# A change to a kernel

A Trainium2 kernel in raw Bass. Each change is traced through the code before it is run; then its result is given, and at the end why.

## The inputs

From the reference program:

~~~python
kernel_name = 'mk_perceiver_d1_seqx_r4_c2b384'
~~~

The reference program's inputs, by name, type and shape:

~~~text
x: float32 [32, 32, 256]
ctx_1024: float32 [32, 257, 256]
L0_xattn_Wq: float32 [256, 256]
L0_xattn_bq: float32 [256]
L0_xattn_Wk: float32 [256, 256]
L0_xattn_bk: float32 [256]
L0_xattn_Wv: float32 [256, 256]
L0_xattn_bv: float32 [256]
L0_attn_Wq: float32 [256, 1024]
L0_attn_Wk: float32 [256, 1024]
L0_attn_Wv: float32 [256, 1024]
L0_attn_Wo: float32 [1024, 256]
L0_attn_W_feat: float32 [64, 128]
L0_ffn_w1: float32 [1024, 256]
L0_ffn_w2: float32 [256, 1024]
~~~

## The kernel

This version passes the check below. Parts that the changes do not touch are left out, as marked.

~~~python
from contextlib import ExitStack
import concourse.bass as bass
import numpy as np
from concourse import mybir
F32 = mybir.dt.float32
F32R = mybir.dt.float32r
BF16 = mybir.dt.bfloat16
ALU = mybir.AluOpType
ACT = mybir.ActivationFunctionType
AX = mybir.AxisListType
P = 128
B, T, D = 32, 32, 256
L = 257
NG = B * T // P
BG = P // T
DC = D // P
H, HD, NF = 16, 64, 128
E = H * HD
PAIRS = H // 2
HALF = NG // 2
TOK = HALF * P
VW = HD + 1
HID = 4 * D
HC = HID // P
LN_EPS, DEN_EPS, Q_EPS = 1e-5, 1e-6, 1e-5
ROUND = 12582912.0
CB = 3
def build(nc, x, ctx, ctxT, xWq, bq, xWk, bk, xWvT, bv, aWq, aWk, aWv, aWo, Wf, w1T, w2T,
          ident_d, mask_d, seq_d, out):
    with ExitStack() as stack:
        def sem(name):
            return stack.enter_context(nc.semaphore(name))
        def bank(name, shape, dt=F32):
            return stack.enter_context(nc.psum_tensor(name, shape, dt))
# ... lines 35 to 37 left out
            def __init__(self, at):
                self.at = at
            def take(self, name, shape, dt=F32):
                t = nc.alloc_sbuf_tensor_at(name, shape, dt, offset=self.at)
                self.at += (int(np.prod(shape[1:])) * size[dt] + 31) // 32 * 32
                return t
# ... lines 44 to 49 left out
        w2q = keep.take("w2q", [P, HC, D], BF16)
        ident = keep.take("ident", [P, P])
# ... lines 52 to 55 left out
        ones = keep.take("ones", [P, P])
# ... lines 57 to 63 left out
        sm = keep.take("sm", [P, 8, NG])
        wsum = keep.take("wsum", [P, 8])
# ... lines 66 to 72 left out
        wv_hi = keep_v.take("wv_hi", [P, DC, E], F32R)
        wv_lo = keep_v.take("wv_lo", [P, DC, E], F32R)
# ... lines 75 to 79 left out
        z = Region(ctx_at)
        y = z.take("y", [P, NG, E])
        wo = z.take("wo", [P, HC, D])
        work_at = max(end_ctx, z.at)
        z = Region(work_at)
        wv_raw = z.take("wv_raw", [P, DC, E])
        w1_raw = z.take("w1_raw", [P, DC, HID])
        w2_raw = w1_raw
        xwq = z.take("xwq", [P, DC, D])
        xwk = z.take("xwk", [P, DC, D])
        xwv = z.take("xwv", [P, DC, D])
        bvb = z.take("bvb", [P, D])
        m_hi = z.take("m_hi", [P, DC, D], F32R)
        m_lo = z.take("m_lo", [P, DC, D], F32R)
        xwv_hi = z.take("xwv_hi", [P, DC, D], F32R)
        xwv_lo = z.take("xwv_lo", [P, DC, D], F32R)
        v1b = z.take("v1b", [P, D + 2])
        xn = z.take("xn", [P, HALF, D])
        xT_hi = z.take("xT_hi", [P, DC, TOK], F32R)
        xT_lo = z.take("xT_lo", [P, DC, TOK], F32R)
        qkT = [z.take(f"qkT{i}", [P, DC, TOK]) for i in range(2)]
        prob = [z.take(f"prob{i}", [P, L + 3]) for i in range(2)]
        plast = [z.take(f"plast{i}", [P, BG]) for i in range(2)]
        pT = z.take("pT", [P, 2, P])
        pTl = z.take("pTl", [P, P])
        cl = z.take("cl", [P, NG, D])
        av = z.take("av", [P, D])
        avT_hi = z.take("avT_hi", [P, DC, P], F32R)
        avT_lo = z.take("avT_lo", [P, DC, P], F32R)
        xn2 = [z.take(f"xn2_{i}", [P, D]) for i in range(2)]
        z2 = Region(work_at)
        X = [[[z2.take(f"X{h}{t}{hd}", [P, TOK]) for hd in range(2)] for t in range(2)] for h in range(2)]
# ... lines 112 to 124 left out
        top = max(z.at, z2.at, z3.at)
        assert top <= nc.sbuf_usable_end, (top, nc.sbuf_usable_end)
        b0, b1, b2, b3 = (bank(f"b{i}", [P, 512]) for i in range(4))
        b45 = bank("b45", [P, 2, 512])
        b67 = bank("b67", [P, 2, 512])
        b4, b5, b6, b7 = b45[:, 0, :], b45[:, 1, :], b67[:, 0, :], b67[:, 1, :]
        ld_x = [sem(f"ld_x{i}") for i in range(2)]
        ld_c, ld_small, ld_wv, ld_xwv, ld_w1, ld_w2, ld_qk, ld_wo, ld_cl = (
            sem(n) for n in ("ld_consts", "ld_small", "ld_wv", "ld_xwv", "ld_w1", "ld_w2",
                             "ld_qk", "ld_wo", "ld_cl"))
        ld_cT = [sem(f"ld_cT{i}") for i in range(CB)]
        ld_cn = [sem(f"ld_cn{i}") for i in range(CB)]
        stored = [sem(f"stored{i}") for i in range(2)]
        dve_step = sem("dve_step")
        setup_mm, setup_cp, setup_pool, setup_dve = (sem(n) for n in ("setup_mm", "setup_cp", "setup_pool", "setup_dve"))
        split1, w_sum, w_bc, w_scale, w_quant = (
            sem(n) for n in ("split1", "w_sum", "w_bc", "w_scale", "w_quant"))
        ln_var = [sem(f"ln_var{i}") for i in range(3)]
        ln_rstd = [sem(f"ln_rstd{i}") for i in range(3)]
        ln_out = [sem(f"ln_out{i}") for i in range(3)]
        t_sum = sem("t_sum")
        xT_mm, xT_h, xT_l = sem("xT_mm"), sem("xT_h"), sem("xT_l")
        qk_mm, qk_cp = sem("qk_mm"), sem("qk_cp")
        sc_mm, sc_bias, sc_exp, pl_cp = sem("sc_mm"), sem("sc_bias"), sem("sc_exp"), sem("pl_cp")
        pT_mm, pT_cp, pTl_cp = sem("pT_mm"), sem("pT_cp"), sem("pTl_cp")
        av_mm, av_cp, avT_mm, avT_h, avT_l = (sem(n) for n in ("av_mm", "av_cp", "avT_mm", "avT_h", "avT_l"))
# ... lines 151 to 166 left out
        def _(sp):
            def load_ctx(g):
                if g >= CB:
                    sp.wait_ge(sc_mm, g - CB + 1)
                sp.dma_start(cT[g % CB][:], ctxT[:, BG * g:BG * (g + 1), :].rearrange(
                    "(c p) b k -> p c b k", p=P)).then_inc(ld_cT[g % CB], 16)
                if g >= CB:
                    sp.wait_ge(av_mm, g - CB + 1)
                sp.dma_start(cn[g % CB][:], ctx[BG * g:BG * (g + 1), 0:2 * P, :].rearrange(
                    "b (p c) d -> p b c d", c=2)).then_inc(ld_cn[g % CB], 16)
            def load_pair(p):
                for t, w in enumerate((aWq, aWk)):
                    sp.dma_start(wp_raw[:, t], w.rearrange("(c p) n -> p c n", p=P)[:, :, bass.ds(p * P, P)]
                                 ).then_inc(ld_qk, 16)
            for h in range(2):
                sp.dma_start(res[:, HALF * h:HALF * (h + 1), :], x.rearrange("(g p) d -> p g d", p=P)[
                    :, HALF * h:HALF * (h + 1), :]).then_inc(ld_x[h], 16)
            sp.dma_start(xwq[:], xWq.rearrange("(c p) d -> p c d", p=P)).then_inc(ld_small, 16)
            sp.dma_start(xwk[:], xWk.rearrange("(c p) d -> p c d", p=P)).then_inc(ld_small, 16)
            sp.dma_start(bqk[:, 0, :], bq).then_inc(ld_small, 16)
            sp.dma_start(bqk[:, 1, :], bk).then_inc(ld_small, 16)
            sp.dma_start(ident[:], ident_d).then_inc(ld_c, 16)
            sp.dma_start(mask[:], mask_d).then_inc(ld_c, 16)
            sp.dma_start(seq_of[:], seq_d).then_inc(ld_c, 16)
            sp.dma_start(feat[0][0:HD, :], Wf).then_inc(ld_c, 16)
            sp.dma_start(feat[1][HD:P, :], Wf).then_inc(ld_c, 16)
            load_ctx(0)
            sp.dma_start(cl[0:BG, :, :], ctx[:, 2 * P, :].rearrange("(g b) d -> b g d", b=BG)).then_inc(ld_cl, 16)
            sp.dma_start(xwv[:], xWvT.rearrange("(c p) d -> p c d", p=P)).then_inc(ld_xwv, 16)
            sp.dma_start(bvb[:], bv.rearrange("(a d) -> a d", a=1).broadcast_to([P, D])).then_inc(ld_xwv, 16)
            load_ctx(1)
            sp.dma_start(wv_raw[:], aWv.rearrange("(c p) n -> p c n", p=P)).then_inc(ld_wv, 16)
            load_ctx(2)
            sp.dma_start(w1_raw[:], w1T.rearrange("(c p) n -> p c n", p=P)).then_inc(ld_w1, 16)
            load_ctx(3)
            load_ctx(4)
            load_ctx(5)
            load_ctx(6)
            load_ctx(7)
            sp.wait_ge(w_quant, 1)
            sp.dma_start(w2_raw[:].rearrange("p c n -> p (c n)").rearrange("p (c n) -> p c n", c=HC),
                         w2T.rearrange("(c p) n -> p c n", p=P)).then_inc(ld_w2, 16)
            load_pair(0)
            sp.wait_ge(av_mm, NG)
            sp.dma_start(wo[:], aWo.rearrange("(c p) n -> p c n", p=P)).then_inc(ld_wo, 16)
            with sp.Fori(1, PAIRS) as p:
                sp.wait_ge(w_split, p * 4)
                load_pair(p)
            outv = out.rearrange("(g p) d -> g p d", p=P)
            for g in range(NG):
                sp.wait_ge(fin_r, g + 1)
                sp.dma_start(outv[g], fin[g % 2][:]).then_inc(stored[g % 2], 16)
            for s in stored:
                sp.wait_ge(s, 16 * NG // 2)
        @block.gpsimd
        def _(pool):
            nc.gpsimd.memset(ones[:], 1.0).then_inc(setup_pool, 1)
            nc.gpsimd.memset(va[:, :, :, HD:VW], 1.0).then_inc(setup_pool, 1)
            pool.wait_ge(setup_dve, 1)
            for h in range(2):
                pool.wait_ge(ln_var[0], h + 1)
                nc.gpsimd.tensor_tensor(lnr[:, 0, HALF * h:HALF * (h + 1)], lnv[:, 0, HALF * h:HALF * (h + 1)],
                                        mh[:, 0:HALF], ALU.pow).then_inc(ln_rstd[0], 1)
            def add_bias(g):
                pool.wait_ge(ln_out[0], g + 1)
                if g == 0:
                    pool.wait_ge(ld_xwv, 32)
                nc.gpsimd.tensor_tensor(res[:, g, :], res[:, g, :], bvb[:], ALU.add).then_inc(setup_pool, 1)
            def rstd(n, g):
                pool.wait_ge(ln_var[n], g + 1)
                nc.gpsimd.tensor_tensor(lnr[:, n, g:g + 1], lnv[:, n, g:g + 1], mh[:, 0:1],
                                        ALU.pow).then_inc(ln_rstd[n], 1)
            add_bias(0)
            pool.wait_ge(ld_xwv, 32)
            nc.gpsimd.tensor_copy(xwv_hi[:], xwv[:]).then_inc(split1, 1)
            pool.wait_ge(split1, 1)
            nc.gpsimd.tensor_tensor(xwv_lo[:], xwv[:], xwv_hi[:].bitcast(F32), ALU.subtract).then_inc(split1, 1)
            add_bias(1)
            pool.wait_ge(ld_wv, 16)
            nc.gpsimd.tensor_copy(wv_hi[:], wv_raw[:]).then_inc(split1, 1)
            pool.wait_ge(split1, 3)
            nc.gpsimd.tensor_tensor(wv_lo[:], wv_raw[:], wv_hi[:].bitcast(F32), ALU.subtract).then_inc(split1, 1)
            for g in range(NG):
                if g + 2 < NG:
                    add_bias(g + 2)
                rstd(1, g)
            def split_pair(p, waits):
                if waits is not None:
                    pool.wait_ge(a_mm, waits)
                pool.wait_ge(ld_qk, p * 32 + 32)
                ones_c = ones[:].rearrange("p (c n) -> p c n", c=1).broadcast_to([P, DC, P])
                for t in range(2):
                    nc.gpsimd.tensor_tensor(wp_hi[:, t], wp_raw[:, t], ones_c, ALU.mult).then_inc(w_split, 1)
                for t in range(2):
                    pool.wait_ge(w_split, p * 4 + 1 + t)
                    nc.gpsimd.tensor_tensor(wp_lo[:, t], wp_raw[:, t], wp_hi[:, t].bitcast(F32),
                                            ALU.subtract).then_inc(w_split, 1)
            split_pair(0, None)
            with pool.Fori(1, PAIRS) as p:
                split_pair(p, p * 4)
            def round_a(g):
                pool.wait_ge(a_scale, g + 1)
                if g >= 1:
                    pool.wait_ge(aq_r, g)
                nc.gpsimd.tensor_scalar(xr3[:], xn3[:], qsc[:, 2, g:g + 1], ROUND, ALU.mult, ALU.add).then_inc(ar_r, 1)
            def round_h(g):
                pool.wait_ge(h_scale, g + 1)
                if g >= 1:
                    pool.wait_ge(hq_r, g)
                nc.gpsimd.tensor_scalar(hr[:], hid[g % 2][:], qsc[:, 6, g:g + 1], ROUND, ALU.mult,
                                        ALU.add).then_inc(hr_r, 1)
            for i in range(NG + 2):
                if 0 <= i - 2 < NG:
# ... lines 280 to 284 left out
        def _(act):
            def copy(dst, src):
                return nc.scalar.activation(dst, src, ACT.Copy)
            def xT(g):
                act.wait_ge(xT_mm, g + 1)
                if g == HALF:
                    act.wait_ge(qk_mm, 2)
                copy(xT_hi[:, :, (g % HALF) * P:(g % HALF + 1) * P], (b6, b7)[g % 2][:, 0:D].rearrange(
                    "p (c n) -> p c n", c=DC)).then_inc(xT_h, 1)
            def qk(h):
                for c in range(DC):
                    act.wait_ge(qk_mm, 2 * h + c + 1)
                    if h == 0 and c == 0:
                        act.wait_ge(setup_cp, 4)
                    nc.scalar.activation(qkT[h][:, c, :], (b0, b2)[c][:], ACT.Identity,
                                         bias=bqk[:, 2, c:c + 1]).then_inc(qk_cp, 1)
            def exp(g):
                act.wait_ge(sc_bias, g + 1)
                if g >= 2:
                    act.wait_ge(pT_mm, g - 1)
                    act.wait_ge(pl_cp, g - 1)
                nc.scalar.activation(prob[g % 2][:, 0:L], b1[:, 0:L], ACT.Exp, bias=sm[:, 2, g:g + 1],
                                     accum_out=sm[:, 3, g:g + 1]).then_inc(sc_exp, 1)
            def pTc(g):
                act.wait_ge(pT_mm, g + 1)
                if g >= 1:
                    act.wait_ge(av_mm, g)
                copy(pT[:], b3[:, 0:2 * P]).then_inc(pT_cp, 1)
            def avT(g):
                act.wait_ge(avT_mm, g + 1)
                if g >= 1:
                    act.wait_ge(wv_mm, g)
                copy(avT_hi[:], b5[:, 0:D]).then_inc(avT_h, 1)
            def nT(g):
                act.wait_ge(nT_mm, g + 1)
                copy(nT_hi[:, :, g * P:(g + 1) * P], b7[:, 0:D]).then_inc(nT_h, 1)
            def vcopy(g, hh):
                act.wait_ge(v_mm, 2 * g + hh + 1)
                if g == 0:
                    act.wait_ge(setup_pool, 2)
                copy(va[:, g, hh * 8:hh * 8 + 8, 0:HD], (b2[:], b6)[hh].rearrange("p (h d) -> p h d", d=HD)
                     ).then_inc(v_cp, 1)
            def weight_sum(n, raw, junk_out, load):
                act.wait_ge(load, 16)
                nc.scalar.activation(junk_out, raw, ACT.Abs, accum_out=wsum[:, n:n + 1]).then_inc(w_sum, 1)
            for h in range(2):
                for g in range(HALF * h, HALF * (h + 1)):
                    xT(g)
                qk(h)
            for i in range(NG + 4):
                if 0 <= i - 4 < NG:
                    nT(i - 4)
                if 0 <= i - 2 < NG:
                    avT(i - 2)
                if i < NG:
                    exp(i)
                if 0 <= i - 4 < NG:
                    vcopy(i - 4, 0)
                if 0 <= i - 1 < NG:
                    pTc(i - 1)
                if 0 <= i - 4 < NG:
                    vcopy(i - 4, 1)
                if i == 4:
                    weight_sum(0, w1_raw[:], w1q[:], ld_w1)
                if i == 10:
                    weight_sum(1, w2_raw[:], w2q[:].rearrange("p c n -> p (c n)").rearrange(
                        "p (c n) -> p c n", c=DC), ld_w2)
            def squares(s, h, war):
                for t in range(2):
                    act.wait_ge(a_mm, s * 2 + 1 + t)
                    if t == 0 and war is not None:
                        act.wait_ge(f_mm, war)
                    for hd in range(2):
                        o = HD * (1 - hd)
                        nc.scalar.activation(X[h][t][hd][o:o + HD, :], (b0, b1)[t][HD * hd:HD * hd + HD, :],
                                             ACT.Square).then_inc(x_sq, 1)
            def features(s, h, war):
                if war is not None:
                    act.wait_ge(s_mm, war)
                for k in range(4):
                    act.wait_ge(f_mm, s * 4 + 1 + k)
                    nc.scalar.activation(phi[h][k % 2][k // 2][:], (b2, b3)[k % 2][:], ACT.Exp).then_inc(f_exp, 1)
            act.wait_ge(split1, 4)
            squares(0, 0, None)
            squares(1, 1, None)
            features(0, 0, None)
            with act.Fori(1, PAIRS) as p:
                squares(p * 2, 0, p * 8 - 4)
                features(p * 2 - 1, 1, p * 2 - 1)
# ... lines 374 to 376 left out
            def yTc(g):
                act.wait_ge(yT_mm, 2 * g + 1)
                if g >= 2:
                    act.wait_ge(o_mm, g - 1)
                copy(yT[g % 2][:, 0:4, :], b0[:]).then_inc(yT_a, 1)
            def cast_a(g):
                act.wait_ge(ar_r, g + 1)
                if g >= 1:
                    act.wait_ge(aqT_mm, g)
                nc.scalar.activation(aq[:], xr3[:], ACT.Copy, bias=-ROUND).then_inc(aq_r, 1)
            def aqTc(g):
                act.wait_ge(aqT_mm, g + 1)
                if g >= 1:
                    act.wait_ge(h_mm, 2 * g)
                copy(aqT[:], b3[:].bitcast(BF16)[:, 0:D]).then_inc(aqT_cp, 1)
# ... lines 392 to 399 left out
            def cast_h(g):
                act.wait_ge(hr_r, g + 1)
                if g >= 1:
                    act.wait_ge(hqT_mm, g)
                nc.scalar.activation(hq[:], hr[:], ACT.Copy, bias=-ROUND).then_inc(hq_r, 1)
            def hqTc(g):
                act.wait_ge(hqT_mm, g + 1)
                if g >= 1:
                    act.wait_ge(f2_mm, g)
                copy(hqT[:], b6.bitcast(BF16)).then_inc(hqT_cp, 1)
# ... lines 410 to 424 left out
        def _(dve):
            count = [0]
            def link(ins):
                count[0] += 1
                ins.then_inc(dve_step, 1)
                dve.wait_ge(dve_step, count[0])
            def mark(ins):
                count[0] += 1
                ins.then_inc(dve_step, 1)
            def settle():
                dve.wait_ge(dve_step, count[0])
            def stats(n, g0, g1):
                for g in range(g0, g1):
                    mark(nc.vector.bn_stats(lns[:, n, g, :], res[:, g, :]))
                settle()
                for g in range(g0, g1):
                    mark(nc.vector.bn_aggr(lnm[:, n, g, :], lns[:, n, g, :]))
                settle()
                nc.vector.tensor_scalar(lnv[:, n, g0:g1], lnm[:, n, g0:g1, 1], LN_EPS, None,
                                        ALU.add).then_inc(ln_var[n], 1)
            def normalise(dst, n, g):
                dve.wait_ge(ln_rstd[n], g // HALF + 1 if n == 0 else g + 1)
                return nc.vector.tensor_scalar(dst, res[:, g, :], lnm[:, n, g, 0:1], lnr[:, n, g:g + 1],
                                               ALU.subtract, ALU.mult)
            def x_norm(g):
                if g >= HALF:
                    dve.wait_ge(xT_mm, g - HALF + 1)
                    dve.wait_ge(t_sum, g - HALF + 1)
                normalise(xn[:, g % HALF, :], 0, g).then_inc(ln_out[0], 1)
            def xT(g):
                dve.wait_ge(xT_h, g + 1)
                if g == HALF:
                    dve.wait_ge(qk_mm, 2)
                at = slice((g % HALF) * P, (g % HALF + 1) * P)
                nc.vector.tensor_tensor(xT_lo[:, :, at], (b6, b7)[g % 2][:, 0:D].rearrange("p (c n) -> p c n", c=DC),
                                        xT_hi[:, :, at].bitcast(F32), ALU.subtract).then_inc(xT_l, 1)
            def t_dot(g):
                dve.wait_ge(ln_out[0], g + 1)
                if g >= 1:
                    dve.wait_ge(t_sum, g)
                nc.vector.tensor_tensor_reduce(av[:], xn[:, g % HALF, :], v1b[:, 0:D], 1.0, 0.0, ALU.mult,
                                               ALU.add, sm[:, 6, g:g + 1]).then_inc(t_sum, 1)
            nc.vector.memset(mh[:], -0.5).then_inc(setup_dve, 1)
            nc.vector.memset(feat[0][HD:P, :], -0.5).then_inc(setup_dve, 1)
            nc.vector.memset(feat[1][0:HD, :], -0.5).then_inc(setup_dve, 1)
            dve.wait_ge(ld_x[0], 16)
            stats(0, 0, HALF)
# ... lines 472 to 475 left out
            dve.wait_ge(ld_c, 80)
            nc.vector.tensor_copy(identb[:], ident[:]).then_inc(setup_cp, 1)
            dve.wait_ge(setup_mm, 1)
            nc.vector.tensor_copy(m_hi[:], b4.rearrange("p (c d) -> p c d", c=DC)).then_inc(setup_cp, 1)
            dve.wait_ge(setup_cp, 2)
            nc.vector.tensor_tensor(m_lo[:], b4.rearrange("p (c d) -> p c d", c=DC), m_hi[:].bitcast(F32),
                                    ALU.subtract).then_inc(setup_cp, 1)
            dve.wait_ge(setup_mm, 2)
            nc.vector.tensor_copy(bqk[:, 2, :], b5[:, 260:260 + 2 * DC].rearrange("p (c t) -> p c t", c=DC)[:, :, 0]
                                  ).then_inc(setup_cp, 1)
            nc.vector.tensor_copy(v1b[:], b5[:, 0:D + 2]).then_inc(setup_cp, 1)
            for g in range(HALF):
                xT(g)
            dve.wait_ge(setup_cp, 5)
            for g in range(HALF):
                t_dot(g)
            for g in range(HALF, NG):
                x_norm(g)
            for g in range(HALF, NG):
                xT(g)
            for g in range(HALF, NG):
                t_dot(g)
            dve.wait_ge(t_sum, NG)
            link(nc.vector.tensor_scalar(sm[:, 5, :], sm[:, 6, :], v1b[:, D:D + 1], None, ALU.add))
            def pTlc(g):
                dve.wait_ge(pT_cp, g + 1)
                if g >= 1:
                    dve.wait_ge(av_mm, g)
                nc.vector.tensor_copy(pTl[0:BG, :], b3[0:BG, 2 * P:3 * P]).then_inc(pTl_cp, 1)
            def avT(g):
                dve.wait_ge(avT_h, g + 1)
                if g >= 1:
                    dve.wait_ge(wv_mm, g)
                nc.vector.tensor_tensor(avT_lo[:], b5[:, 0:D], avT_hi[:].bitcast(F32),
                                        ALU.subtract).then_inc(avT_l, 1)
            def softmax_bias(g):
                dve.wait_ge(sc_mm, g + 1)
                link(nc.vector.tensor_reduce(sm[:, 0, g:g + 1], b1[:, 0:L], AX.X, ALU.max))
                link(nc.vector.tensor_tensor(sm[:, 1, g:g + 1], sm[:, 0, g:g + 1], sm[:, 5, g:g + 1], ALU.add))
                nc.vector.tensor_tensor(sm[:, 2, g:g + 1], sm[:, 5, g:g + 1], sm[:, 1, g:g + 1],
                                        ALU.subtract).then_inc(sc_bias, 1)
            def avc(g):
                dve.wait_ge(av_mm, g + 1)
                if g >= 1:
                    dve.wait_ge(avT_mm, g)
                nc.vector.tensor_scalar(av[:], b4[:, 0:D], sm[:, 4, g:g + 1], None, ALU.mult).then_inc(av_cp, 1)
            def x1(g):
                dve.wait_ge(wv_mm, g + 1)
                dve.wait_ge(setup_pool, 3 + g)
                nc.vector.tensor_tensor(res[:, g, :], b0[:, 0:D], res[:, g, :], ALU.add).then_inc(x1_cp, 1)
            def x2_norm(g):
                if g >= 2:
                    dve.wait_ge(nT_mm, g - 1)
                normalise(xn2[g % 2][:], 1, g).then_inc(ln_out[1], 1)
            def nT(g):
                dve.wait_ge(nT_h, g + 1)
                nc.vector.tensor_tensor(nT_lo[:, :, g * P:(g + 1) * P], b7[:, 0:D].rearrange("p (c n) -> p c n", c=DC),
                                        nT_hi[:, :, g * P:(g + 1) * P].bitcast(F32), ALU.subtract).then_inc(nT_l, 1)
            def plastc(g):
                dve.wait_ge(sc_exp, g + 1)
                if g >= 2:
                    dve.wait_ge(pT_mm, g - 1)
                nc.vector.tensor_scalar(plast[g % 2][:], seq_of[:], prob[g % 2][:, L - 1:L], None,
                                        ALU.mult).then_inc(pl_cp, 1)
                mark(nc.vector.reciprocal(sm[:, 4, g:g + 1], sm[:, 3, g:g + 1]))
            def weight_scale(n):
                dve.wait_ge(w_bc, n + 1)
                nc.vector.tensor_scalar(wsum[:, 2 + n:3 + n], b5[:, 510:511], 1.0 / (D * HID), Q_EPS,
                                        ALU.mult, ALU.max).then_inc(w_scale, 1)
            def quantise_w(n, raw, dst):
                dve.wait_ge(w_scale, n + 1)
                mark(nc.vector.tensor_scalar(wsum[:, 4:5], wsum[:, 2 + n:3 + n], 0.5, None, ALU.mult))
                link(nc.vector.tensor_scalar(wsum[:, 5:6], wsum[:, 2 + n:3 + n], -0.5, None, ALU.mult))
                link(nc.vector.tensor_scalar(dst, raw, wsum[:, 5:6], None, ALU.is_lt))
                nc.vector.scalar_tensor_tensor(out=dst, in0=raw, scalar=wsum[:, 4:5], in1=dst,
                                               op0=ALU.is_gt, op1=ALU.subtract).then_inc(w_quant, 1)
            for i in range(NG + 5):
                if i == 5 or i == 11:
                    weight_scale(0 if i == 5 else 1)
                if 0 <= i - 2 < NG:
                    settle()
                    avc(i - 2)
                if 0 <= i - 4 < NG:
                    nT(i - 4)
                if i < NG:
                    softmax_bias(i)
                if 0 <= i - 2 < NG:
                    avT(i - 2)
                if i < NG:
                    plastc(i)
                if 0 <= i - 2 < NG:
                    x1(i - 2)
                if 0 <= i - 1 < NG:
                    pTlc(i - 1)
                if 0 <= i - 2 < NG:
                    dve.wait_ge(x1_cp, i - 1)
                    stats(1, i - 2, i - 1)
                    x2_norm(i - 2)
                if i == 5:
                    quantise_w(0, w1_raw[:].rearrange("p c n -> p (c n)"), w1q[:].rearrange("p c n -> p (c n)"))
                if i == 11:
                    quantise_w(1, w2_raw[:].rearrange("p c n -> p (c n)"), w2q[:].rearrange("p c n -> p (c n)"))
            def copies(s, h, war):
                for t in range(2):
                    dve.wait_ge(x_sq, s * 4 + 2 + 2 * t)
                    if t == 0 and war is not None:
                        dve.wait_ge(f_mm, war)
                    for hd in range(2):
                        o = HD * hd
                        nc.vector.tensor_copy(X[h][t][hd][o:o + HD, :], (b0, b1)[t][o:o + HD, :]).then_inc(x_cp, 1)
            def masked(s, h):
                dve.wait_ge(s_mm, s + 1)
                mb = mask[:].rearrange("p (a n) -> p a n", a=1).broadcast_to([P, 2 * HALF, P])
                nc.vector.tensor_tensor(smk[h][:].rearrange("p a (g n) -> p (a g) n", n=P),
                                        b45[:].rearrange("p a (g n) -> p (a g) n", n=P), mb,
                                        ALU.mult).then_inc(s_mask, 1)
            def outputs(s, h, pair):
                dve.wait_ge(n_mm, s + 1)
# ... lines 594 to 617 left out
            def yTc(g):
                dve.wait_ge(yT_mm, 2 * g + 2)
                if g >= 2:
                    dve.wait_ge(o_mm, g - 1)
                nc.vector.tensor_copy(yT[g % 2][:, 4:8, :].rearrange("p c n -> p (c n)"), b1[:]).then_inc(yT_d, 1)
            def x2(g):
                dve.wait_ge(o_mm, g + 1)
                nc.vector.tensor_tensor(res[:, g, :], b2[:, 0:D], res[:, g, :], ALU.add).then_inc(x2_cp, 1)
                dve.wait_ge(x2_cp, g + 1)
                stats(2, g, g + 1)
            def scales(k, n, g, ready):
                link(nc.vector.tensor_scalar(qsc[:, k + 1, g:g + 1], qsc[:, k, g:g + 1], Q_EPS, 1.0 / 127.0,
                                             ALU.max, ALU.mult))
                nc.vector.reciprocal(qsc[:, k + 2, g:g + 1], qsc[:, k + 1, g:g + 1]).then_inc(ready, 1)
                nc.vector.tensor_scalar(qsc[:, k + 3, g:g + 1], qsc[:, k + 1, g:g + 1], wsum[:, 2 + n:3 + n],
                                        None, ALU.mult).then_inc(out_scale[n], 1)
            def quant_a(g):
                if g >= 1:
                    dve.wait_ge(ar_r, g)
                normalise(xn3[:], 2, g).then_inc(ln_out[2], 1)
                dve.wait_ge(ln_out[2], g + 1)
                link(nc.vector.tensor_reduce(qsc[:, 0, g:g + 1], xn3[:], AX.X, ALU.max, apply_absolute_value=True))
                scales(0, 0, g, a_scale)
            def quant_h(g):
                dve.wait_ge(h_act, 2 * g + 2)
                link(nc.vector.tensor_reduce(qsc[:, 4, g:g + 1], hid[g % 2][:], AX.X, ALU.max,
                                             apply_absolute_value=True))
                scales(4, 1, g, h_scale)
            def final(g):
                dve.wait_ge(f2_mm, g + 1)
                dve.wait_ge(out_scale[1], g + 1)
                if g >= 2:
                    dve.wait_ge(stored[g % 2], 16 * (g // 2))
                nc.vector.scalar_tensor_tensor(out=fin[g % 2][:], in0=b7[:, 0:D], scalar=qsc[:, 7, g:g + 1],
                                               in1=res[:, g, :], op0=ALU.mult, op1=ALU.add).then_inc(fin_r, 1)
# ... lines 653 to 665 left out
        def _(pe):
            def three(acc, l_hi, l_lo, r_hi, r_lo, first, last):
                pe.matmul(acc, l_hi, r_lo, start=first, stop=False)
                pe.matmul(acc, l_lo, r_hi, start=False, stop=False)
                return pe.matmul(acc, l_hi, r_hi, start=False, stop=last)
# ... lines 671 to 686 left out
            mm.then_inc(setup_mm, 1)
            def xT(g):
                pe.wait_ge(ln_out[0], g + 1)
                if g == 0:
                    pe.wait_ge(ld_c, 80)
                if g >= 2:
                    pe.wait_ge(xT_l, g - 1)
                for c in range(DC):
                    mm = pe.transpose((b6, b7)[g % 2][:, c * P:(c + 1) * P], xn[:, g % HALF, c * P:(c + 1) * P], ident[:])
                mm.then_inc(xT_mm, 1)
            def qk(h):
                pe.wait_ge(xT_l, HALF * (h + 1))
                if h == 0:
                    pe.wait_ge(setup_cp, 3)
                for m in range(DC):
                    if h == 1:
                        pe.wait_ge(qk_cp, m + 1)
                    for c in range(DC):
                        mm = three((b0, b2)[m][:], m_hi[:, c, m * P:(m + 1) * P], m_lo[:, c, m * P:(m + 1) * P],
                                   xT_hi[:, c, :], xT_lo[:, c, :], c == 0, c == DC - 1)
                    mm.then_inc(qk_mm, 1)
            def scores(g):
                if g == 0:
                    pe.wait_ge(qk_cp, 4)
                pe.wait_ge(ld_cT[g % CB], 16 * (g // CB + 1))
                if g >= 1:
                    pe.wait_ge(sc_exp, g)
                for c in range(DC):
                    for b in range(BG):
                        at = (g % HALF) * P + T * b
                        mm = pe.matmul(b1[T * b:T * (b + 1), 0:L], qkT[g // HALF][:, c, at:at + T],
                                       cT[g % CB][:, c, b, :], start=(c == 0), stop=(c == DC - 1))
                mm.then_inc(sc_mm, 1)
            def pTt(g):
                pe.wait_ge(pl_cp, g + 1)
                if g >= 1:
                    pe.wait_ge(pTl_cp, g)
                for c in range(2):
                    pe.transpose(b3[:, c * P:(c + 1) * P], prob[g % 2][:, c:2 * P:2], ident[:])
                pe.transpose(b3[0:BG, 2 * P:3 * P], plast[g % 2][:], ident[:]).then_inc(pT_mm, 1)
            def avm(g):
                pe.wait_ge(pT_cp, g + 1)
                pe.wait_ge(pTl_cp, g + 1)
                pe.wait_ge(ld_cn[g % CB], 16 * (g // CB + 1))
                if g == 0:
                    pe.wait_ge(ld_cl, 16)
                if g >= 1:
                    pe.wait_ge(av_cp, g)
                pe.matmul(b4[:, 0:D], pTl[0:BG, :], cl[0:BG, g, :], start=True, stop=False, skip_group_check=True)
                for c in range(2):
                    for b in range(BG):
                        mm = pe.matmul(b4[T * b:T * (b + 1), 0:D], pT[:, c, T * b:T * (b + 1)],
                                       cn[g % CB][:, b, c, :], start=False, stop=(c == 1), skip_group_check=True)
                mm.then_inc(av_mm, 1)
            def avTt(g):
                pe.wait_ge(av_cp, g + 1)
                if g == 0:
                    pe.wait_ge(setup_cp, 5)
                if g >= 1:
                    pe.wait_ge(avT_l, g)
                if g == 3:
                    pe.wait_ge(w_scale, 1)
                for c in range(DC):
                    mm = pe.transpose(b5[:, c * P:(c + 1) * P], av[:, c * P:(c + 1) * P], ident[:])
                mm.then_inc(avT_mm, 1)
            def wv(g):
                pe.wait_ge(avT_l, g + 1)
                if g == 0:
                    pe.wait_ge(split1, 2)
                if g >= 1:
                    pe.wait_ge(x1_cp, g)
                for c in range(DC):
                    mm = three(b0[:, 0:D], avT_hi[:, c, :], avT_lo[:, c, :], xwv_hi[:, c, :], xwv_lo[:, c, :],
                               c == 0, c == DC - 1)
                mm.then_inc(wv_mm, 1)
            def nT(g):
                pe.wait_ge(ln_out[1], g + 1)
                if g >= 1:
                    pe.wait_ge(nT_l, g)
                for c in range(DC):
                    mm = pe.transpose(b7[:, c * P:(c + 1) * P], xn2[g % 2][:, c * P:(c + 1) * P], ident[:])
                mm.then_inc(nT_mm, 1)
            def values(g, hh):
                pe.wait_ge(nT_l, g + 1)
                if g == 0:
                    pe.wait_ge(split1, 4)
                if g >= 1:
                    pe.wait_ge(v_cp, 2 * g + hh - 1)
                for c in range(DC):
                    mm = three((b2[:], b6)[hh], nT_hi[:, c, g * P:(g + 1) * P], nT_lo[:, c, g * P:(g + 1) * P],
                               wv_hi[:, c, 512 * hh:512 * (hh + 1)], wv_lo[:, c, 512 * hh:512 * (hh + 1)],
                               c == 0, c == DC - 1)
                mm.then_inc(v_mm, 1)
            def weight_scale(n):
                pe.wait_ge(w_sum, n + 1)
                pe.matmul(b5[:, 510:512], ones[:], wsum[:, n:n + 1].broadcast_to([P, 2]), start=True,
                          stop=True).then_inc(w_bc, 1)
            for h in range(2):
                for g in range(HALF * h, HALF * (h + 1)):
                    xT(g)
                qk(h)
            for i in range(NG + 4):
                if i < NG:
                    scores(i)
                if 0 <= i - 2 < NG:
                    avTt(i - 2)
                if 0 <= i - 4 < NG:
                    values(i - 4, 0)
                if 0 <= i - 2 < NG:
                    wv(i - 2)
                if 0 <= i - 1 < NG:
                    pTt(i - 1)
                if 0 <= i - 4 < NG:
                    values(i - 4, 1)
                if 0 <= i - 1 < NG:
                    avm(i - 1)
                if 0 <= i - 3 < NG:
                    nT(i - 3)
                if i == 4:
                    weight_scale(0)
                if i == 10:
                    weight_scale(1)
            def project(s, h):
                for t in range(2):
                    for c in range(DC):
                        mm = three((b0, b1)[t][:], wp_hi[:, t, c, :], wp_lo[:, t, c, :],
                                   nT_hi[:, c, TOK * h:TOK * (h + 1)], nT_lo[:, c, TOK * h:TOK * (h + 1)],
                                   c == 0, c == DC - 1)
                    mm.then_inc(a_mm, 1)
            def exponents(s, h, first=False):
                pe.wait_ge(x_cp, s * 4 + 4)
                pe.wait_ge(x_sq, s * 4 + 4)
                for k in range(4):
                    if not (first and k < 2):
                        pe.wait_ge(f_exp, s * 4 + k - 1)
                    pe.matmul((b2, b3)[k % 2][:], feat[k // 2][:], X[h][k % 2][k // 2][:], start=True,
                              stop=True).then_inc(f_mm, 1)
            def attention(s, h, first=False):
                pe.wait_ge(f_exp, s * 4 + 4)
# ... lines 826 to 885 left out
            def aqTt(g):
                pe.wait_ge(aq_r, g + 1)
                if g >= 1:
                    pe.wait_ge(aqT_cp, g)
                for c in range(DC):
                    mm = pe.transpose(b3[:].bitcast(BF16)[:, c * P:(c + 1) * P], aq[:, c * P:(c + 1) * P], identb[:])
                mm.then_inc(aqT_mm, 1)
# ... lines 893 to 931 left out
def kernel(**inputs):
# ... lines 933 to 950 left out
    for name, v in data.items():
        v = np.ascontiguousarray(v)
        arrays[f"in_{name}"] = v
        args[name] = nc.dram_tensor(f"in_{name}", v.shape, F32, kind="ExternalInput").ap()
    args["out"] = nc.dram_tensor("out", (B * T, D), F32, kind="ExternalOutput").ap()
# ... lines 956 to 959 left out
~~~

## The check

Each version is built for the chip and then run in the instruction-level simulator with its race detector on. The run must end, and the outputs must be finite and agree with the reference within bounds. A version can fail by a data race, a semaphore race, a deadlock, NaN or inf, wrong values, a read of memory that it has not written, or a refusal by the build. The simulator fills memory that was never written with NaN and refuses most reads of bytes that still belong to an earlier tile. The race detector takes semaphore waits and drains, with what follows from them, as order. Queue order serves between TensorE's matmuls and transposes, except in the row-tile case below; on another engine it does not order a compute instruction's write after an earlier compute instruction's read, whatever the distance. It also counts as data races, when nothing orders them, two engines on one PSUM bank and 32-partition quadrant, reads included; two matmuls from different row tiles of one tiling mode into one bank and quadrant; and two Pool instructions in which different Q7 cores both read or both write the same 16 partitions, the cores being counted from each operand's start partition. A wait on an engine's compute instruction covers its earlier compute instructions. Most reads of SBUF or PSUM bytes last written under another tensor's name are refused, padding included.

## Change 1, to the kernel above

~~~diff
--- before.py
+++ after.py
@@ -83,8 +83,6 @@
         work_at = max(end_ctx, z.at)
         z = Region(work_at)
         wv_raw = z.take("wv_raw", [P, DC, E])
-        w1_raw = z.take("w1_raw", [P, DC, HID])
-        w2_raw = w1_raw
         xwq = z.take("xwq", [P, DC, D])
         xwk = z.take("xwk", [P, DC, D])
         xwv = z.take("xwv", [P, DC, D])
@@ -95,6 +93,9 @@
         xwv_lo = z.take("xwv_lo", [P, DC, D], F32R)
         v1b = z.take("v1b", [P, D + 2])
         xn = z.take("xn", [P, HALF, D])
+        zw = Region(z.at)
+        w1_raw = zw.take("w1_raw", [P, DC, HID])
+        w2_raw = zw.take("w2_raw", [P, HC, D])
         xT_hi = z.take("xT_hi", [P, DC, TOK], F32R)
         xT_lo = z.take("xT_lo", [P, DC, TOK], F32R)
         qkT = [z.take(f"qkT{i}", [P, DC, TOK]) for i in range(2)]
@@ -102,6 +103,7 @@
         plast = [z.take(f"plast{i}", [P, BG]) for i in range(2)]
         pT = z.take("pT", [P, 2, P])
         pTl = z.take("pTl", [P, P])
+        assert z.at >= zw.at
         cl = z.take("cl", [P, NG, D])
         av = z.take("av", [P, D])
         avT_hi = z.take("avT_hi", [P, DC, P], F32R)
@@ -128,6 +130,10 @@
         b45 = bank("b45", [P, 2, 512])
         b67 = bank("b67", [P, 2, 512])
         b4, b5, b6, b7 = b45[:, 0, :], b45[:, 1, :], b67[:, 0, :], b67[:, 1, :]
+        def xT_bank(g):
+            return b7 if g in (1, 3) else b6
+        def qk_bank(h, c):
+            return ((b0, b2), (b2, b6))[h][c][:, :]
         ld_x = [sem(f"ld_x{i}") for i in range(2)]
         ld_c, ld_small, ld_wv, ld_xwv, ld_w1, ld_w2, ld_qk, ld_wo, ld_cl = (
             sem(n) for n in ("ld_consts", "ld_small", "ld_wv", "ld_xwv", "ld_w1", "ld_w2",
@@ -137,6 +143,7 @@
         stored = [sem(f"stored{i}") for i in range(2)]
         dve_step = sem("dve_step")
         setup_mm, setup_cp, setup_pool, setup_dve = (sem(n) for n in ("setup_mm", "setup_cp", "setup_pool", "setup_dve"))
+        wv_split = sem("wv_split")
         split1, w_sum, w_bc, w_scale, w_quant = (
             sem(n) for n in ("split1", "w_sum", "w_bc", "w_scale", "w_quant"))
         ln_var = [sem(f"ln_var{i}") for i in range(3)]
@@ -195,17 +202,13 @@
             sp.dma_start(xwv[:], xWvT.rearrange("(c p) d -> p c d", p=P)).then_inc(ld_xwv, 16)
             sp.dma_start(bvb[:], bv.rearrange("(a d) -> a d", a=1).broadcast_to([P, D])).then_inc(ld_xwv, 16)
             load_ctx(1)
+            load_ctx(2)
             sp.dma_start(wv_raw[:], aWv.rearrange("(c p) n -> p c n", p=P)).then_inc(ld_wv, 16)
-            load_ctx(2)
+            for g in range(3, NG):
+                load_ctx(g)
+            sp.wait_ge(sc_mm, NG)
             sp.dma_start(w1_raw[:], w1T.rearrange("(c p) n -> p c n", p=P)).then_inc(ld_w1, 16)
-            load_ctx(3)
-            load_ctx(4)
-            load_ctx(5)
-            load_ctx(6)
-            load_ctx(7)
-            sp.wait_ge(w_quant, 1)
-            sp.dma_start(w2_raw[:].rearrange("p c n -> p (c n)").rearrange("p (c n) -> p c n", c=HC),
-                         w2T.rearrange("(c p) n -> p c n", p=P)).then_inc(ld_w2, 16)
+            sp.dma_start(w2_raw[:], w2T.rearrange("(c p) n -> p c n", p=P)).then_inc(ld_w2, 16)
             load_pair(0)
             sp.wait_ge(av_mm, NG)
             sp.dma_start(wo[:], aWo.rearrange("(c p) n -> p c n", p=P)).then_inc(ld_wo, 16)
@@ -242,10 +245,6 @@
             pool.wait_ge(split1, 1)
             nc.gpsimd.tensor_tensor(xwv_lo[:], xwv[:], xwv_hi[:].bitcast(F32), ALU.subtract).then_inc(split1, 1)
             add_bias(1)
-            pool.wait_ge(ld_wv, 16)
-            nc.gpsimd.tensor_copy(wv_hi[:], wv_raw[:]).then_inc(split1, 1)
-            pool.wait_ge(split1, 3)
-            nc.gpsimd.tensor_tensor(wv_lo[:], wv_raw[:], wv_hi[:].bitcast(F32), ALU.subtract).then_inc(split1, 1)
             for g in range(NG):
                 if g + 2 < NG:
                     add_bias(g + 2)
@@ -289,14 +288,14 @@
                 act.wait_ge(xT_mm, g + 1)
                 if g == HALF:
                     act.wait_ge(qk_mm, 2)
-                copy(xT_hi[:, :, (g % HALF) * P:(g % HALF + 1) * P], (b6, b7)[g % 2][:, 0:D].rearrange(
+                copy(xT_hi[:, :, (g % HALF) * P:(g % HALF + 1) * P], xT_bank(g)[:, 0:D].rearrange(
                     "p (c n) -> p c n", c=DC)).then_inc(xT_h, 1)
             def qk(h):
                 for c in range(DC):
                     act.wait_ge(qk_mm, 2 * h + c + 1)
                     if h == 0 and c == 0:
                         act.wait_ge(setup_cp, 4)
-                    nc.scalar.activation(qkT[h][:, c, :], (b0, b2)[c][:], ACT.Identity,
+                    nc.scalar.activation(qkT[h][:, c, :], qk_bank(h, c), ACT.Identity,
                                          bias=bqk[:, 2, c:c + 1]).then_inc(qk_cp, 1)
             def exp(g):
                 act.wait_ge(sc_bias, g + 1)
@@ -327,28 +326,32 @@
             def weight_sum(n, raw, junk_out, load):
                 act.wait_ge(load, 16)
                 nc.scalar.activation(junk_out, raw, ACT.Abs, accum_out=wsum[:, n:n + 1]).then_inc(w_sum, 1)
-            for h in range(2):
-                for g in range(HALF * h, HALF * (h + 1)):
-                    xT(g)
-                qk(h)
+            for g in range(HALF):
+                xT(g)
+            qk(0)
             for i in range(NG + 4):
                 if 0 <= i - 4 < NG:
                     nT(i - 4)
+                if 0 <= i - 1 < NG:
+                    pTc(i - 1)
                 if 0 <= i - 2 < NG:
                     avT(i - 2)
+                if i < HALF:
+                    xT(HALF + i)
                 if i < NG:
                     exp(i)
+                if i == 2:
+                    act.wait_ge(ld_wv, 16)
+                    copy(wv_hi[:], wv_raw[:]).then_inc(wv_split, 1)
                 if 0 <= i - 4 < NG:
                     vcopy(i - 4, 0)
-                if 0 <= i - 1 < NG:
-                    pTc(i - 1)
-                if 0 <= i - 4 < NG:
                     vcopy(i - 4, 1)
-                if i == 4:
+                if i == HALF - 1:
+                    qk(1)
+                if i == 9:
                     weight_sum(0, w1_raw[:], w1q[:], ld_w1)
                 if i == 10:
-                    weight_sum(1, w2_raw[:], w2q[:].rearrange("p c n -> p (c n)").rearrange(
-                        "p (c n) -> p c n", c=DC), ld_w2)
+                    weight_sum(1, w2_raw[:], w2q[:], ld_w2)
             def squares(s, h, war):
                 for t in range(2):
                     act.wait_ge(a_mm, s * 2 + 1 + t)
@@ -364,7 +367,7 @@
                 for k in range(4):
                     act.wait_ge(f_mm, s * 4 + 1 + k)
                     nc.scalar.activation(phi[h][k % 2][k // 2][:], (b2, b3)[k % 2][:], ACT.Exp).then_inc(f_exp, 1)
-            act.wait_ge(split1, 4)
+            act.wait_ge(w_quant, 2)
             squares(0, 0, None)
             squares(1, 1, None)
             features(0, 0, None)
@@ -456,13 +459,12 @@
                 if g == HALF:
                     dve.wait_ge(qk_mm, 2)
                 at = slice((g % HALF) * P, (g % HALF + 1) * P)
-                nc.vector.tensor_tensor(xT_lo[:, :, at], (b6, b7)[g % 2][:, 0:D].rearrange("p (c n) -> p c n", c=DC),
+                nc.vector.tensor_tensor(xT_lo[:, :, at], xT_bank(g)[:, 0:D].rearrange("p (c n) -> p c n", c=DC),
                                         xT_hi[:, :, at].bitcast(F32), ALU.subtract).then_inc(xT_l, 1)
             def t_dot(g):
                 dve.wait_ge(ln_out[0], g + 1)
-                if g >= 1:
-                    dve.wait_ge(t_sum, g)
-                nc.vector.tensor_tensor_reduce(av[:], xn[:, g % HALF, :], v1b[:, 0:D], 1.0, 0.0, ALU.mult,
+                dve.wait_ge(xT_mm, g + 1)
+                nc.vector.tensor_tensor_reduce(xn[:, g % HALF, :], xn[:, g % HALF, :], v1b[:, 0:D], 1.0, 0.0, ALU.mult,
                                                ALU.add, sm[:, 6, g:g + 1]).then_inc(t_sum, 1)
             nc.vector.memset(mh[:], -0.5).then_inc(setup_dve, 1)
             nc.vector.memset(feat[0][HD:P, :], -0.5).then_inc(setup_dve, 1)
@@ -489,14 +491,12 @@
             dve.wait_ge(setup_cp, 5)
             for g in range(HALF):
                 t_dot(g)
-            for g in range(HALF, NG):
-                x_norm(g)
-            for g in range(HALF, NG):
-                xT(g)
-            for g in range(HALF, NG):
-                t_dot(g)
-            dve.wait_ge(t_sum, NG)
-            link(nc.vector.tensor_scalar(sm[:, 5, :], sm[:, 6, :], v1b[:, D:D + 1], None, ALU.add))
+            def t_bias(h):
+                dve.wait_ge(t_sum, HALF * (h + 1))
+                link(nc.vector.tensor_scalar(sm[:, 5, HALF * h:HALF * (h + 1)], sm[:, 6, HALF * h:HALF * (h + 1)],
+                                             v1b[:, D:D + 1], None, ALU.add))
+            t_bias(0)
+            x_norm(HALF)
             def pTlc(g):
                 dve.wait_ge(pT_cp, g + 1)
                 if g >= 1:
@@ -540,7 +540,7 @@
                 mark(nc.vector.reciprocal(sm[:, 4, g:g + 1], sm[:, 3, g:g + 1]))
             def weight_scale(n):
                 dve.wait_ge(w_bc, n + 1)
-                nc.vector.tensor_scalar(wsum[:, 2 + n:3 + n], b5[:, 510:511], 1.0 / (D * HID), Q_EPS,
+                nc.vector.tensor_scalar(wsum[:, 2 + n:3 + n], b5[:, 508 + 2 * n:509 + 2 * n], 1.0 / (D * HID), Q_EPS,
                                         ALU.mult, ALU.max).then_inc(w_scale, 1)
             def quantise_w(n, raw, dst):
                 dve.wait_ge(w_scale, n + 1)
@@ -549,29 +549,38 @@
                 link(nc.vector.tensor_scalar(dst, raw, wsum[:, 5:6], None, ALU.is_lt))
                 nc.vector.scalar_tensor_tensor(out=dst, in0=raw, scalar=wsum[:, 4:5], in1=dst,
                                                op0=ALU.is_gt, op1=ALU.subtract).then_inc(w_quant, 1)
-            for i in range(NG + 5):
-                if i == 5 or i == 11:
-                    weight_scale(0 if i == 5 else 1)
+            for i in range(NG + 4):
+                if i >= 10:
+                    weight_scale(i - 10)
                 if 0 <= i - 2 < NG:
                     settle()
                     avc(i - 2)
                 if 0 <= i - 4 < NG:
                     nT(i - 4)
+                if 0 <= i - 1 < NG:
+                    pTlc(i - 1)
+                if 0 <= i - 2 < NG:
+                    avT(i - 2)
+                if i < HALF:
+                    xT(HALF + i)
                 if i < NG:
                     softmax_bias(i)
-                if 0 <= i - 2 < NG:
-                    avT(i - 2)
-                if i < NG:
                     plastc(i)
                 if 0 <= i - 2 < NG:
                     x1(i - 2)
-                if 0 <= i - 1 < NG:
-                    pTlc(i - 1)
-                if 0 <= i - 2 < NG:
                     dve.wait_ge(x1_cp, i - 1)
                     stats(1, i - 2, i - 1)
                     x2_norm(i - 2)
-                if i == 5:
+                if i < HALF:
+                    t_dot(HALF + i)
+                    if i < HALF - 1:
+                        x_norm(HALF + i + 1)
+                    else:
+                        t_bias(1)
+                if i == 2:
+                    dve.wait_ge(wv_split, 1)
+                    nc.vector.tensor_tensor(wv_lo[:], wv_raw[:], wv_hi[:].bitcast(F32), ALU.subtract).then_inc(wv_split, 1)
+                if i == 10:
                     quantise_w(0, w1_raw[:].rearrange("p c n -> p (c n)"), w1q[:].rearrange("p c n -> p (c n)"))
                 if i == 11:
                     quantise_w(1, w2_raw[:].rearrange("p c n -> p (c n)"), w2q[:].rearrange("p c n -> p (c n)"))
@@ -690,9 +699,9 @@
                 if g == 0:
                     pe.wait_ge(ld_c, 80)
                 if g >= 2:
-                    pe.wait_ge(xT_l, g - 1)
+                    pe.wait_ge(xT_l, g - 1 if g < HALF else g)
                 for c in range(DC):
-                    mm = pe.transpose((b6, b7)[g % 2][:, c * P:(c + 1) * P], xn[:, g % HALF, c * P:(c + 1) * P], ident[:])
+                    mm = pe.transpose(xT_bank(g)[:, c * P:(c + 1) * P], xn[:, g % HALF, c * P:(c + 1) * P], ident[:])
                 mm.then_inc(xT_mm, 1)
             def qk(h):
                 pe.wait_ge(xT_l, HALF * (h + 1))
@@ -700,14 +709,14 @@
                     pe.wait_ge(setup_cp, 3)
                 for m in range(DC):
                     if h == 1:
-                        pe.wait_ge(qk_cp, m + 1)
+                        pe.wait_ge(qk_cp, 2)
                     for c in range(DC):
-                        mm = three((b0, b2)[m][:], m_hi[:, c, m * P:(m + 1) * P], m_lo[:, c, m * P:(m + 1) * P],
+                        mm = three(qk_bank(h, m), m_hi[:, c, m * P:(m + 1) * P], m_lo[:, c, m * P:(m + 1) * P],
                                    xT_hi[:, c, :], xT_lo[:, c, :], c == 0, c == DC - 1)
                     mm.then_inc(qk_mm, 1)
             def scores(g):
-                if g == 0:
-                    pe.wait_ge(qk_cp, 4)
+                if g == 0 or g == HALF:
+                    pe.wait_ge(qk_cp, 2 * (g // HALF) + 2)
                 pe.wait_ge(ld_cT[g % CB], 16 * (g // CB + 1))
                 if g >= 1:
                     pe.wait_ge(sc_exp, g)
@@ -744,8 +753,6 @@
                     pe.wait_ge(setup_cp, 5)
                 if g >= 1:
                     pe.wait_ge(avT_l, g)
-                if g == 3:
-                    pe.wait_ge(w_scale, 1)
                 for c in range(DC):
                     mm = pe.transpose(b5[:, c * P:(c + 1) * P], av[:, c * P:(c + 1) * P], ident[:])
                 mm.then_inc(avT_mm, 1)
@@ -769,7 +776,8 @@
             def values(g, hh):
                 pe.wait_ge(nT_l, g + 1)
                 if g == 0:
-                    pe.wait_ge(split1, 4)
+                    pe.wait_ge(wv_split, 2)
+                    pe.wait_ge(qk_cp, 4)
                 if g >= 1:
                     pe.wait_ge(v_cp, 2 * g + hh - 1)
                 for c in range(DC):
@@ -779,33 +787,36 @@
                 mm.then_inc(v_mm, 1)
             def weight_scale(n):
                 pe.wait_ge(w_sum, n + 1)
-                pe.matmul(b5[:, 510:512], ones[:], wsum[:, n:n + 1].broadcast_to([P, 2]), start=True,
+                if n == 1:
+                    pe.wait_ge(w_scale, 1)
+                pe.matmul(b5[:, 508 + 2 * n:510 + 2 * n], ones[:], wsum[:, n:n + 1].broadcast_to([P, 2]), start=True,
                           stop=True).then_inc(w_bc, 1)
-            for h in range(2):
-                for g in range(HALF * h, HALF * (h + 1)):
-                    xT(g)
-                qk(h)
+            for g in range(HALF):
+                xT(g)
+            qk(0)
             for i in range(NG + 4):
+                if 0 <= i - 1 < NG:
+                    pTt(i - 1)
+                if 0 <= i - 2 < NG:
+                    avTt(i - 2)
                 if i < NG:
                     scores(i)
-                if 0 <= i - 2 < NG:
-                    avTt(i - 2)
+                if i < HALF:
+                    xT(HALF + i)
                 if 0 <= i - 4 < NG:
                     values(i - 4, 0)
                 if 0 <= i - 2 < NG:
                     wv(i - 2)
                 if 0 <= i - 1 < NG:
-                    pTt(i - 1)
+                    avm(i - 1)
                 if 0 <= i - 4 < NG:
                     values(i - 4, 1)
-                if 0 <= i - 1 < NG:
-                    avm(i - 1)
+                if i == HALF - 1:
+                    qk(1)
                 if 0 <= i - 3 < NG:
                     nT(i - 3)
-                if i == 4:
-                    weight_scale(0)
-                if i == 10:
-                    weight_scale(1)
+                if i == 9 or i == 10:
+                    weight_scale(i - 9)
             def project(s, h):
                 for t in range(2):
                     for c in range(DC):
~~~

### Trace

1. The hunks in order.
 - Regions: w1_raw and w2_raw move to `zw`, which starts at xT_hi's offset; w2_raw becomes its own tensor [P, HC, D]; an assert requires `z.at >= zw.at` after pTl.
 - `xT_bank`: g 1 and 3 use b7, all others b6. `qk_bank`: h=0 uses b0/b2, h=1 uses b2/b6. New semaphore `wv_split`.
 - SP: w1 and w2 loads come after `sc_mm >= NG`; the `w_quant` wait goes.
 - Pool: the wv split goes. ACT: half 1 of xT/qk moves into the loop, with the wv_hi copy at i=2 and weight sums at 9 and 10.
 - DVE: t_dot in place in xn; `t_bias`; wv_lo at i=2; scales at i=10, 11.
 - PE: new loop order, waits and b5 columns 508 to 511.

2. Space. xT_hi and xT_lo take 2*512*4 = 4096 bytes each, qkT two of 4096, prob two of 260*4 = 1040 rounded to 1056, plast two of 32 (BG=4, 16 bytes), pT 1024, pTl 512. The sum is 16384+2112+64+1536 = 20096. zw needs 8192+8192 = 16384, so the assert holds. z shrinks by 8192.

3. Do the w1/w2 loads overwrite live bytes? w1_raw covers xT_hi and xT_lo, w2_raw covers qkT0 and qkT1. The load waits for `sc_mm >= 8`: scores(7) has completed. Scores is the last reader of qkT, and qk(1) read xT before it. DVE xT's reads of xT_hi precede xT_l=8, which PE qk(1) awaited. The ACT writes of qkT are covered by scores(4)'s `qk_cp >= 4`. Closed. The later read of w1_raw follows `ld_w1`; every byte is rewritten under the new name.

4. Does z2 (X, phi and others at work_at) still clash with wv_raw, w1_raw and w2_raw? ACT now awaits `w_quant >= 2` before squares. Quantise_w(1) is the last reader of w2_raw and comes after the wv_lo subtract on DVE. Pool's final wp writes and SP's load_pair(0) follow placements in left-out lines; load_pair(0) was earlier gated by w_quant 1 and now by sc_mm 8. If wp_raw sat over work_at, the old gate would not have protected w2_raw or xn2 either, so nothing printed shows overlap.

5. PE prologue: xT(0..3) use b6, b7, b6, b7; g=2 awaits xT_l 1, g=3 awaits 2. qk(0) goes to b0 and b2. Loop i=0: scores(0) awaits qk_cp 2; xT(4) awaits ln_out[0] 5 and xT_l 4, in b6. i=1: pTt(0), scores(1), xT(5) awaits xT_l 5, b6, avm(0). i=2: xT(6). i=3: xT(7), then qk(1) awaiting xT_l 8 and writing b2 and b6. b2's earlier reader, ACT qk(0), is covered by qk_cp 2; b6's reader by xT_l 8. Matching bank use: nT(0) at i=3 uses b7, last read by DVE xT(3), covered by xT_l 4. wv in b0 at i=2: ACT's qk(0) reads are covered by qk_cp 2. Values(0,*) in b2 and b6 await qk_cp 4. Closed.

6. ACT xT_hi overwrite for g=4..7. For g=4 qk_mm 2 is awaited, so half 0's readers are done; DVE xT(4) does likewise. ACT xT(g) reads b6 while DVE reads b6? DVE awaits xT_h g+1; PE refills only after xT_l. In the prologue, banks alternate: ACT copies b7 for g=1 while DVE reads b6. Closed.

7. DVE xn in-place. t_dot(0..3) await xT_mm g+1, so PE's transposes have read. Then t_bias(0) awaits t_sum 4. x_norm(4) writes xn[0], awaiting xT_mm 1 and t_sum 1. At i=0: xT(4), softmax_bias(0), plastc(0), t_dot(4), x_norm(5) awaiting t_sum 2. x_norm(7) is emitted at i=2; i=3 gives t_bias(1). Semaphore t_sum: all DVE increments, without the old chain `wait t_sum g`; they come from one engine in order. tensor_tensor_reduce reads and writes the same elements in xn with equal patterns, as elementwise. sm[:,6] columns are disjoint. av as junk is gone, removing a conflict with avc.

8. sm[:,5] columns 4..7 are needed at softmax_bias(4), i=4; t_bias(1) links at i=3. Closed. link's dve_step waits count every mark, consistent.

9. Deadlock walk at i=0. PE: scores(0), xT(4) needing DVE x_norm(4), emitted before the loop. ACT: xT(4), exp(0). DVE: xT(4) needs xT_h 5, ACT's first step; then softmax_bias(0) needs sc_mm 1, done. plastc(0) needs exp(0).
 i=1: PE pTt(0) needs pl_cp 1; scores(1) needs sc_exp 1; xT(5) needs x_norm(5) at the end of DVE i=0; avm(0) needs pT_cp, pTl_cp. ACT: pTc(0), xT(5), exp(1). DVE: pTlc(0) needs pT_cp 1, xT(5), softmax_bias(1), plastc(1), t_dot(5), x_norm(6).
 i=2: PE pTt(1) needs pl_cp 2, pTl_cp 1; avTt(0) needs av_cp 1. DVE avc(0) needs av_mm 1. DVE pTlc(1) needs pT_cp 2; ACT pTc(1) needs pT_mm 2 and av_mm 1. Then avT both, scores(2), xT(6), exp(2), wv(0), avm(1). x1(0) needs wv_mm 1 and setup_pool 3. The order closes.

10. wv at i=2: ACT awaits ld_wv. SP issues wv after load_ctx(2), which has no wait, so it arrives. DVE then wv_lo. Values(0) at i=4 awaits wv_split 2. Is wv_split's two-engine count safe? DVE waits for 1 before it adds the second, so only ACT can give 1. wv_hi is F32R written by ACT Copy, as xT_hi is. wv_lo and wv_raw are both in SBUF on DVE, legal.

11. Are the wv regions (keep_v) in conflict with anything early? ACT writes wv_hi at i=2 and DVE wv_lo likewise; Pool wrote them earlier in the old order, so the later time gives no new earlier overlap.

12. SP order: load_ctx(3) awaits sc_mm 1, av_mm 1; load_ctx(7) awaits av_mm 5; then sc_mm 8. PE's scores(7) at i=7 needs cT 7, which awaits sc_mm 5, but SP must first pass load_ctx(6)'s av_mm 4 (avm(3), i=4). av_mm 5 for cn 7 is at i=5. No cycle. ld_w1 is awaited at ACT i=9, after scores(7).

13. Tail. ACT i=8: nT(4), pTc(7), avT(6), vcopy(4). i=9: nT(5), avT(7), vcopy(5), weight_sum(0). PE i=9: avTt(7), values(5), wv(7), nT(6), weight_scale(0) awaiting w_sum 1. b5 bank: at i=9 avTt(7) is read by ACT and DVE avT(7); wv(7) awaited avT_l 8, so b5 is quiet. PE i=10: values(6,0) needs v_cp 11, nT(7), weight_scale(1) awaits w_sum 2 and w_scale 1. DVE i=10: weight_scale(0) comes first and reads b5, awaiting w_bc 1. DVE is at i=10 before nT(6). PE weight_scale(0) follows nT(6), whose ln_out[1] 7 comes from x2_norm(6) at DVE i=8 and nT_l 6 from DVE i=9 nT(5). Closed.

14. PE i=10: nT(7) needs nT_l 7 from DVE nT(6) at i=10, after weight_scale(0), available. Then quantise_w(0) at DVE i=10. ACT weight_sum(0) writes w1q as junk; quantise_w rewrites it after w_scale 1, hence after w_sum 1. DVE i=11: weight_scale(1), nT(7) needs nT_h 8, ACT i=11 nT(7), PE done. DVE quantise_w(0) linked writes of wsum[4], wsum[5] versus quantise_w(1) writing wsum[4] again: the reader is the last scalar_tensor_tensor with w_quant only.

15. Does anything order quantise_w(1)'s write of wsum[:,4:5] after that read? The old code had settle and many waits between, at i=5 and i=11. Now between them lie weight_scale(1) with wait `w_bc >= 2` and nT(7) with `nT_h >= 8`, then `w_scale >= 2`. The Trainium skill says a Vector wait is needed for same-engine hazards, and here `dve.wait_ge(w_scale, n + 1)` with n=1 is met only by the DVE instruction of weight_scale(1), issued after quantise_w(0). That wait covers the earlier instructions, so the write is ordered.

16. b3 and b1 under the new order. pTt(g) awaits pl_cp g+1 and pTl_cp g; DVE pTlc(g-1) had awaited pT_cp g, so both readers of b3 are done. ACT pTc(g) awaits av_mm g before rewriting pT, as does pTlc for pTl. scores(g) awaits sc_exp g, and exp follows DVE's sc_bias. Ordered.

17. Entry to the attention phase: project(0,0) rewrites b0 and b1. x1(7), the last b0 reader, precedes x2_norm(7), whose ln_out[1] 8 PE awaited in nT(7). b1's last reader exp(7) precedes pl_cp 8, awaited in pTt(7). Exponents and attention are partly left out; the printed part awaits x_sq, which follows all vcopy reads of b2.

18. Weighing. No fault was found. The riskiest new access is the w1/w2 load over xT and qkT, closed by `sp.wait_ge(sc_mm, NG)`; next is quantise_w's reuse of wsum[:,4:5], closed by the w_scale wait. What remains is the unseen placement of the wp tensors and the z2/z3 members. The forecast is a pass.

Verdict before the run: it passes the check (chance of passing: 82 in 100).

### Result

The version passed the check.

## Why change 1 passed

A near version failed with a data race:

~~~text
RaceCondition: Single-core race (core 0)
WRITE(av_110) without proper synchronization with prior op WRITE(av_110) which is DVE instruction #61, but this WRITE is only synchronized with DVE instructions through #60.
Prior Instruction I-908 : DVE TENSOR_TENSOR_REDUCE wait:S[t_sum]>=5 out=[dt.float32@av_110_set:[[256, 128], [1, 256]], dt.float32@sm_69_set+53:[[64, 128], [1, 1]]] in=[dt.float32@xn_96_set+256:[[1024, 128], [1, 256]], dt.float32@v1b_95_set:[[258, 128], [1, 256]], 0, 1] isa_opcode=174 verify=True op_name=TENSOR_TENSOR_REDUCE rd1_en=True subdim=0 shape=CustomDveShape.TTSS imm2=0.0 row=1 perf_max=0 stateful=False 
[cut]
~~~

From that version to this one:

~~~diff
--- before.py
+++ after.py
@@ -464,7 +464,6 @@
             def t_dot(g):
                 dve.wait_ge(ln_out[0], g + 1)
-                if g >= 1:
-                    dve.wait_ge(t_sum, g)
-                nc.vector.tensor_tensor_reduce(av[:], xn[:, g % HALF, :], v1b[:, 0:D], 1.0, 0.0, ALU.mult,
+                dve.wait_ge(xT_mm, g + 1)
+                nc.vector.tensor_tensor_reduce(xn[:, g % HALF, :], xn[:, g % HALF, :], v1b[:, 0:D], 1.0, 0.0, ALU.mult,
                                                ALU.add, sm[:, 6, g:g + 1]).then_inc(t_sum, 1)
             nc.vector.memset(mh[:], -0.5).then_inc(setup_dve, 1)
~~~

The place where the near version broke was `av`. In the kernel before the change, `t_dot` wrote `av` as junk output, and `dve.wait_ge(t_sum, NG)` before the loop ordered all of those writes ahead of the first `avc`. The change moves `t_dot(4..7)` into the loop, where `avc` also writes `av`.

The near version kept `av` as the junk output. Its message names a `TENSOR_TENSOR_REDUCE` waiting on `t_sum`>=5 and writing `sm` offset 53 = 6*8+5, so `t_dot(5)`, at i=1. The unordered later write is cut from the message; among the printed lines it can only be `avc(0)` at i=2, since the next `t_dot` waits for `t_sum`. The `settle()` before it covers the last `mark`, the reciprocal in `plastc(1)`, issued just before `t_dot(5)`. This fits "through #60", since `t_dot` raises `t_sum`, not `dve_step`.

This version writes the product over its own input in `xn`, so among the printed lines only `avc` writes `av`. That needs order, and it is there: the new `dve.wait_ge(xT_mm, g + 1)` lets the transpose read `xn` first, and `x_norm`, as before, waits `t_sum, g - HALF + 1` before refilling the slot. The dropped `t_sum` chain only ordered the writes of `av`.

The rule comes from the check and the message: queue order on DVE does not order two writes of the same bytes. The simulator pass settles nothing about the chip; the near version was not run there.

The trace in hindsight. Step 7 decided it: "av as junk is gone, removing a conflict with avc". It also gave the `xT_mm` and `t_sum` waits that make the in-place write safe. Step 15 says the skill calls for a wait on "same-engine hazards"; the Vector page's measured warning concerns read-after-write, while the hazard there is a write after a read, for which the rule is the check's. Its closing line, the `w_scale` wait, is right. Steps 4 and 11 rested on left-out placements (`wp_raw`, the `keep_v` base); step 11 closes on a guess from the old order. The pass settles those doubts for the simulator. Step 18 ranks the w1/w2 load riskiest, yet the near run broke at `av`.

To carry over. When a prologue loop on DVE is interleaved with a main loop, check every scratch buffer that both write, junk outputs included, and find the semaphore wait that covers the earlier write; a `settle()` covers instructions only up to the last counted one, so it covers a `t_dot` only when a counted instruction follows it.
